# A change to a kernel

A Trainium2 kernel in raw Bass. Each change is traced through the code before it is run; then its result is given, and at the end why.

## The inputs

From the reference program:

~~~python
kernel_name = 'mk_adaln_ffn_d1_seqx_r8_489a11'
~~~

The reference program's inputs, by name, type and shape:

~~~text
x: float32 [8, 128, 256]
cond_2048: float32 [8, 256]
L0_cond_ada_w: float32 [256, 1536]
L0_cond_ada_b: float32 [1536]
L0_cond_qkv_w: float32 [256, 6144]
L0_cond_qkv_b: float32 [6144]
L0_cond_out_w: float32 [2048, 256]
L0_cond_out_b: float32 [256]
L0_cond_ffn_w1: float32 [256, 1024]
L0_cond_ffn_b1: float32 [1024]
L0_cond_ffn_w2: float32 [1024, 256]
L0_cond_ffn_b2: float32 [256]
L0_ffn_W_fc: float32 [1024, 256]
L0_ffn_W_proj: float32 [256, 1024]
~~~

## The kernel

This version passes the check below. Parts that the changes do not touch are left out, as marked.

~~~python
from contextlib import ExitStack
import concourse.bass as bass
from concourse import mybir
F32 = mybir.dt.float32
F32R = mybir.dt.float32r
BF16 = mybir.dt.bfloat16
ALU = mybir.AluOpType
ACT = mybir.ActivationFunctionType
AX = mybir.AxisListType
P = 128
B = 8
D = 256
KD = D // P
H = 16
HG = 4
NG = H // HG
SQ = 4
NQ = B // SQ
TQ = SQ * P
HID = 1024
NC = HID // P
UG = NQ * HG
NU = NG * UG
GROUP = 64
SCALE = float(P) ** -0.5
# ... lines 26 to 29 left out
SHIFT1, SCALE1, GATE1, SHIFT2, SCALE2, GATE2 = (KD * n for n in range(6))
NA = 6 * KD
QB, KB, VB = NA, NA + H, NA + 2 * H
# ... lines 33 to 35 left out
NBIAS = F2B + KD
BQ, BK, BV, BS, BO, BY = 0, 1, 2, 3, 4, 6
def adaln_block(nc, x, cond, ada_w, ada_b, qkv_w, qkv_b, out_w, out_b, ffn_w1, ffn_b1, ffn_w2, ffn_b2,
                w_fc, w_proj, out):
    ctx = ExitStack()
    with ctx:
        def sb(name, shape, dt=F32):
            return ctx.enter_context(nc.sbuf_tensor(name, shape, dt))
        def sem(name):
            return ctx.enter_context(nc.semaphore(name))
# ... lines 46 to 48 left out
        xfull = sb("xfull", [P, KD, TQ])
        x_hi = sb("x_hi", [P, KD, B * P], F32R)
        x_lo = sb("x_lo", [P, KD, B * P], F32R)
        raw_qk = sb("raw_qk", [P, 2 * KD, HG * P])
# ... lines 53 to 55 left out
        wqk_hi = sb("wqk_hi", [P, 2 * KD, HG * P], F32R)
        wqk_lo = sb("wqk_lo", [P, 2 * KD, HG * P], F32R)
        wv_hi = sb("wv_hi", [P, KD, HG * P], F32R)
        wv_lo = sb("wv_lo", [P, KD, HG * P], F32R)
# ... lines 60 to 76 stand in the diff
        o_hi = sb("o_hi", [P, TQ], F32R)
        o_lo = sb("o_lo", [P, TQ], F32R)
        negmax = sb("negmax", [P, 2, SQ])
        nbias = sb("nbias", [P, 2, SQ])
        rowsum = sb("rowsum", [P, 2, SQ])
# ... lines 82 to 94 left out
        bias = sb("bias", [P, NBIAS])
# ... lines 96 to 112 left out
        ada_w2 = xr[:, :, :].rearrange("p (k a) d -> p k (a d)", k=KD)
# ... lines 114 to 118 left out
        w1_chunks, wv_chunks, wo_chunks = (
            tuple(t.rearrange("p (c t) -> p c t", t=TQ) for t in (hi, lo)) for hi, lo in (
# ... lines 121 to 126 stand in the diff
        cond_in, arow_in, bias_in, ada1_in, ada2_in = (
            sem(n) for n in ("cond_in", "arow_in", "bias_in", "ada1_in", "ada2_in"))
        x_in = [sem(f"x{n}_in") for n in range(NQ)]
        wqk0_in = sem("wqk0_in")
        wqk_in, wv_in, wo_in, tern_in = sem("wqk_in"), sem("wv_in"), sem("wo_in"), sem("tern_in")
# ... lines 132 to 137 left out
        mod_a, mod_d, xs_hi, xs_lo = sem("mod_a"), sem("mod_d"), sem("xs_hi"), sem("xs_lo")
        x01_hi, xn0_done, xt0_done = sem("x01_hi"), sem("xn0_done"), sem("xt0_done")
        wqk_h, wqk_l, wv_h, wv_l, wo_h, wo_l = (
            sem(n) for n in ("wqk_h", "wqk_l", "wv_h", "wv_l", "wo_h", "wo_l"))
# ... lines 142 to 149 stand in the diff
            sem(n) for n in ("t_cast", "t_summed", "t_scaled", "t_thrd", "t_cmp", "t_q", "t_done"))
        gated, gt_mm, xr_done, xrt_mm, xrT_done = (
            sem(n) for n in ("gated", "gt_mm", "xr_done", "xrt_mm", "xrT_done"))
# ... lines 153 to 158 left out
        ones_set, root_done, rms_done, eps_set = sem("ones_set"), sem("root_done"), sem("rms_done"), sem("eps_set")
        block = ctx.enter_context(nc.Block())
        qkv_v = qkv_w.rearrange("(k p) (s g n) -> g s p k n", p=P, s=3, g=NG)
        out_v = out_w.rearrange("(g a p) d -> g p a d", g=NG, a=HG)
# ... lines 163 to 183 stand in the diff
            return (o2_hi, o2_lo) if isinstance(i, int) and i == NU - 2 else (o_hi, o_lo)
# ... lines 185 to 191 left out
        def _(sp):
# ... lines 193 to 240 left out
        def _(pool):
# ... lines 242 to 246 left out
            def lo_part(lo, raw, hi, hi_sem, count, lo_sem):
                pool.wait_ge(hi_sem, count)
                nc.gpsimd.tensor_tensor(lo, raw, hi.bitcast(F32), ALU.subtract).then_inc(lo_sem, 1)
            def wv_lo_part(k, count):
                lo_part(wv_lo[:, k, :], raw_v[:, k, :], wv_hi[:, k, :], wv_h, count, wv_l)
            def wqk_lo_part(a, count):
                s = slice(a * P, (a + 1) * P)
                lo_part(wqk_lo[:, :, s], raw_qk[:, :, s], wqk_hi[:, :, s], wqk_h, count, wqk_l)
# ... lines 255 to 279 left out
            def ternary_values(G):
                pool.wait_ge(t_q, G + 1)
                dst = t_w[:, G, :] if isinstance(G, int) else t_w[:, bass.ds(G, 1), :].rearrange("p g n -> p (g n)")
# ... lines 283 to 293 stand in the diff
                if last:
                    for n in W1_AT.get(j, ()):
                        w1_lo_part(n)
                    if j == 5:
                        ternary_signs(G)
                    if j == 6:
                        ternary_values(G)
                        rstd_of(2)
# ... lines 302 to 315 stand in the diff
            pool.wait_ge(xs_lo, KD)
            for k in range(KD):
                wv_lo_part(k, k + 1)
            wqk_lo_part(1, 2)
# ... lines 320 to 329 stand in the diff
                    if j == 1:
# ... lines 331 to 338 left out
        def _(act):
            def hi_part(hi, raw, hi_sem):
                nc.scalar.activation(hi, raw, ACT.Copy).then_inc(hi_sem, 1)
# ... lines 342 to 344 left out
            def wqk_hi_part(a, loaded, loads=wqk_in):
                act.wait_ge(loads, loaded)
                hi_part(wqk_hi[:, :, a * P:(a + 1) * P], raw_qk[:, :, a * P:(a + 1) * P], wqk_h)
            def wo_hi_part(n, loaded):
# ... lines 349 to 355 stand in the diff
                if e >= 1:
                    act.wait_ge(xs_lo, KD * e)
                for s in range(SQ):
                    b = quad * SQ + s
# ... lines 360 to 370 stand in the diff
            def biased_hi(hi, psum, at, ready, count, hi_sem):
                act.wait_ge(ready, count)
                act.nop(nofuse=True)
# ... lines 374 to 382 stand in the diff
                return (G, j - 1) if j else (G - 1, UG - 1)
            def copy_xrT(quad, src):
# ... lines 385 to 388 left out
            def w2_hi_part(n):
                act.wait_ge(w2_in, 16 * (n // 2 + 1))
                hi_part(w2_hi[:, n * TQ:(n + 1) * TQ], raw_w2[:, n % 2 * TQ:(n % 2 + 1) * TQ], w2_h)
# ... lines 392 to 428 stand in the diff
                        nc.scalar.activation(t_bf[:, :], t_raw[:, :, :].rearrange("p a b -> p (a b)"), ACT.Copy).then_inc(t_cast, 1)
                    if j in W2_AT and j != UG - 1:
                        w2_hi_part(W2_AT[j])
                    for n in W1_AT.get(j, ()):
# ... lines 433 to 444 stand in the diff
            nc.scalar.activation(bias[:, 0:NA], bank[6][:, 0:NA], ACT.Copy).then_inc(small_cp, 1)
            wqk_hi_part(0, 32, wqk0_in)
            modulate(0, SHIFT1, SCALE1, bank[0:2])
            for k in range(KD):
                wkeep_v(k, 16)
# ... lines 450 to 469 stand in the diff
            nc.scalar.activation(scratch[:, :], neg_half[:, :], ACT.Gelu)
            o_hi_part(NG - 1, UG - 1)
# ... lines 472 to 551 left out
        def _(dve):
# ... lines 553 to 564 left out
            def normalise(e, src):
# ... lines 566 to 575 left out
                for s in range(SQ):
                    n = e * SQ + s
                    m = nc.vector.tensor_scalar(xn_e[:, s, :], src[:, quad * SQ + s, :], mv[:, n, 0:1], rstd[:, n:n + 1],
                                                ALU.subtract, ALU.mult)
                    if e == 0 and s < SQ - 1:
# ... lines 581 to 587 stand in the diff
                if e:
                    dve.wait_ge(xs_lo, KD * e)
                for s in range(SQ):
                    b = quad * SQ + s
# ... lines 592 to 598 stand in the diff
                    between()
                dve.wait_ge(mod_d, e + 1)
# ... lines 601 to 613 stand in the diff
                    dve.wait_ge(xs_hi, count + k)
                    x_lo_part(quad, k)
            def plain_lo(lo, psum, hi, ready, count, lo_sem):
                dve.wait_ge(ready, count)
                nc.vector.tensor_tensor(lo, psum, hi.bitcast(F32), ALU.subtract).then_inc(lo_sem, 1)
# ... lines 619 to 627 stand in the diff
                nc.vector.scalar_tensor_tensor(out=lo[:, :], in0=bank[BO][:, :], scalar=bias[:, bass.ds(HG * G + VB + j % HG, 1)],
                                               in1=hi[:, :].bitcast(F32), op0=ALU.add, op1=ALU.subtract).then_inc(o_l, 1)
            def before(G, j, n):
                return (G, j - n) if j >= n else (G - 1, UG + j - n)
# ... lines 632 to 660 left out
            def ternary_compare(G, sign):
                dve.wait_ge(t_thrd, G + 1)
                w = t_bf[:, :].rearrange("p (s c) -> p s c", c=GROUP)
                dst = (t_up if sign > 0 else t_dn)[:, :].rearrange("p (s c) -> p s c", c=GROUP)
                nc.vector.scalar_tensor_tensor(out=dst, in0=w, scalar=float(sign), in1=t_thr[:, :].unsqueeze(2).broadcast_to([P, NS, GROUP]),
                                               op0=ALU.mult, op1=ALU.is_gt).then_inc(t_cmp, 1)
            def add_residual(quad):
                dve.wait_ge(gt_mm, quad + 1)
                for n in range(2):
                    s = slice(quad * SQ + 2 * n, quad * SQ + 2 * n + 2)
# ... lines 671 to 679 stand in the diff
                dve.wait_ge(s_mm, i + 1)
                nc.vector.tensor_reduce(negmax[:, j % 2, :], bank[BS][:, :].rearrange("p (s t) -> p s t", s=SQ),
# ... lines 682 to 688 stand in the diff
                if last and j == UG - 2:
                    add_residual(0)
                if last and j == UG - 1:
# ... lines 692 to 713 stand in the diff
            def ada_part(n, c0, c1, s0, src):
# ... lines 715 to 719 left out
                nc.vector.tensor_scalar(ada[:, s0:s0 + KD, :], ada[:, s0:s0 + KD, :], 1.0, None, ALU.add).then_inc(ada_ready, 1)
            ada_part(0, 0, GATE1, SCALE1, bank[5])
            modulate(0, SHIFT1, SCALE1, bank[0:2])
# ... lines 723 to 738 stand in the diff
            def h_lo_part(quad, c):
# ... lines 740 to 856 left out
        @block.tensor
# ... lines 858 to 894 stand in the diff
            def pv(G, j):
                a, quad = j % HG, j // HG
                pe.wait_ge(p_done, UG * G + j + 1)
                if isinstance(G, int) and UG * G + j == NU - 2:
                    pe.wait_ge(o_l, NU - 2)
                pe.wait_ge(v_done, UG * G + SQ * (quad + 1))
                for s in range(SQ):
# ... lines 902 to 952 stand in the diff
            pe.wait_ge(ident_set, 1)
# ... lines 954 to 960 left out
            def ada_product(c0, c1, w, dst):
                at = 0 if w is ada_w1 else GATE1
                for c in range(c0, c1):
                    for k in range(KD):
                        m = nc.tensor.matmul(dst[:, c * B:(c + 1) * B], w[:, k, (c - at) * P:(c - at + 1) * P],
                                             condT[:, k, :], start=k == 0, stop=k == KD - 1)
                m.then_inc(ada_mm, 1)
# ... lines 968 to 1013 left out
            nc.tensor.transpose(bank[4][:, 0:NBIAS - NA], brow, ident[0:NBIAS - NA, 0:NBIAS - NA]).then_inc(small_t, 1)
# ... lines 1015 to 1022 stand in the diff
            pe.wait_ge(mod_a, 2)
            pe.wait_ge(mod_d, 2)
            pe.wait_ge(ada2_in, 16)
# ... lines 1026 to 1039 stand in the diff
                    for c in range(KD):
# ... lines 1041 to 1048 left out
                m.then_inc(xrt_mm, 1)
# ... lines 1050 to 1057 stand in the diff
                if n >= 2:
# ... lines 1059 to 1215 left out
~~~

## The check

Each version is built for the chip and then run in the instruction-level simulator with its race detector on. The run must end, and the outputs must be finite and agree with the reference within bounds. A version can fail by a data race, a semaphore race, a deadlock, NaN or inf, wrong values, a read of memory that it has not written, or a refusal by the build. The simulator fills memory that was never written with NaN and refuses most reads of bytes that still belong to an earlier tile.

## Change 1, to the kernel above

~~~diff
--- before.py
+++ after.py
@@ -60,17 +60,27 @@
         wo_hi = sb("wo_hi", [P, HG, D], F32R)
         wo_lo = sb("wo_lo", [P, HG, D], F32R)
         w1_hi = sb("w1_hi", [P, KD * HID], F32R)
+        w1_lo_at = nc.sbuf_base
         w1_lo = sb("w1_lo", [P, KD * HID], F32R)
+        xc = nc.alloc_sbuf_tensor_at("xc", [P, 4, TQ], F32, offset=w1_lo_at)
         w2_hi = sb("w2_hi", [P, NC * D], F32R)
+        w2_lo_at = nc.sbuf_base
         w2_lo = sb("w2_lo", [P, NC * D], F32R)
+        ws = nc.alloc_sbuf_tensor_at("ws", [P, 4, HG * P], F32, offset=w2_lo_at)
         hid_at = nc.sbuf_base
         hid_hi = sb("hid_hi", [P, NC, TQ], F32R)
         hid_lo = sb("hid_lo", [P, NC, TQ], F32R)
         vals = nc.alloc_sbuf_tensor_at("vals", [P, B, HG * P], F32, offset=hid_at)
-        xn1 = nc.alloc_sbuf_tensor_at("xn1", [P, SQ, D], F32, offset=hid_at + NC * TQ * 4)
+        pairs_at = hid_at + NC * TQ * 4
+        q1T = nc.alloc_sbuf_tensor_at("q1T", [P, HG, TQ], F32, offset=pairs_at)
+        k1T = nc.alloc_sbuf_tensor_at("k1T", [P, HG, TQ], F32, offset=pairs_at + HG * TQ * 4)
+        xn1 = nc.alloc_sbuf_tensor_at("xn1", [P, SQ, D], F32, offset=pairs_at)
+        xq0 = nc.alloc_sbuf_tensor_at("xq0", [P, KD, TQ], F32, offset=pairs_at + 2 * TQ * 4)
         qT = sb("qT", [P, TQ])
         kT = sb("kT", [P, TQ])
+        o2_at = nc.sbuf_base
         o2_hi = sb("o2_hi", [P, TQ], F32R)
+        u3 = nc.alloc_sbuf_tensor_at("u3", [P, TQ], F32, offset=o2_at)
         o2_lo = sb("o2_lo", [P, TQ], F32R)
         prob = sb("prob", [P, 2, SQ, P])
         probT = sb("probT", [P, SQ, P])
@@ -121,6 +131,9 @@
                 (w1_hi[:, :], w1_lo[:, :]),
                 (wv_hi[:, :, :].rearrange("p a b -> p (a b)"), wv_lo[:, :, :].rearrange("p a b -> p (a b)")),
                 (wo_hi[:, :, :].rearrange("p a b -> p (a b)"), wo_lo[:, :, :].rearrange("p a b -> p (a b)"))))
+        xc_hi, xc_lo = (t[:, :].rearrange("p (c t) -> p c t", c=4) for t in (w1_hi, w1_lo))
+        ws_hi, ws_lo = (t[:, :].rearrange("p (c t) -> p c t", c=4) for t in (w2_hi, w2_lo))
+        p1, u2 = xfull[:, 0, :], xfull[:, 1, :]
         w1T = wqk_hi[:, :, :].rearrange("p a b -> p (a b)")
         w2T = wqk_lo[:, :, :].rearrange("p a b -> p (a b)")
         bank = [ctx.enter_context(nc.psum_tensor(f"bank{n}", [P, TQ], F32)) for n in range(8)]
@@ -142,8 +155,12 @@
         w1_h, w1_l, w2_h, w2_l = (sem(n) for n in ("w1_h", "w1_l", "w2_h", "w2_l"))
         q_mm, k_mm, s_mm, t_mm, v_mm, pv_mm, out_mm = (
             sem(n) for n in ("q_mm", "k_mm", "s_mm", "t_mm", "v_mm", "pv_mm", "out_mm"))
-        q_done, k_done, exp_done, p_done, v_done, o_h, o_l = (
-            sem(n) for n in ("q_done", "k_done", "exp_done", "p_done", "v_done", "o_h", "o_l"))
+        exp_done, p_done, v_done, o_h, o_l = (sem(n) for n in ("exp_done", "p_done", "v_done", "o_h", "o_l"))
+        q0_done, k0_done, q1_done, k1_done = (sem(n) for n in ("q0_done", "k0_done", "q1_done", "k1_done"))
+        p1_mm, p2_mm, p3_mm, p4_mm, p5_mm, p6_mm, p7_mm = (sem(f"p{n}_mm") for n in range(1, 8))
+        p1_cp, u2_cp, u3_cp = sem("p1_cp"), sem("u2_cp"), sem("u3_cp")
+        xc_raw, xc_h, xc_l = sem("xc_raw"), sem("xc_h"), sem("xc_l")
+        ws_raw, ws_h, ws_l = sem("ws_raw"), sem("ws_h"), sem("ws_l")
         max_done, nb_done, rinv_done, y_acc = (sem(n) for n in ("max_done", "nb_done", "rinv_done", "y_acc"))
         norm_done = sem("norm_done")
         t_cast, t_summed, t_scaled, t_thrd, t_cmp, t_q, t_done = (
@@ -163,21 +180,27 @@
         w2_v = ffn_w2.rearrange("(n c p) d -> n p c d", n=2, p=P)
         fc_v = w_fc.rearrange("(g n p) d -> g p n d", g=NG, p=P)
         proj_v = w_proj.rearrange("(m p) (g c) -> g p m c", p=P, g=NG)
-        V_AT = {1: (4, 5), 2: (6, 7), 5: (0, 1), 6: (2, 3)}
+        BE = BO + 1
+        PAIR_AT = {4: 0, 0: 1, 1: 2, 2: 3}
+        V_AT = {3: ((4, BQ), (5, BK), (6, BE), (7, BQ)), 5: ((0, BQ), (1, BK)), 6: ((2, BQ),), 7: ((3, BK),)}
+        V_LAST = {3: ((4, BQ), (5, BK)), 4: ((6, BE),), 5: ((7, BE),)}
+        WQK_AT = {3: 0, 5: 1, 7: 2, 0: 3}
         W1_AT = {3: (0, 1), 4: (2, 3)}
         W2_AT = {2: 0, 3: 1, 6: 2, 7: 3}
         ON_SCALAR = (3, 5)
         Y3 = (2, 3, 4, 5, 7, 2, 3, 6)
         V_FIRST = (BV, BO, BO + 1, BY)
-        def v_count(G, j, n):
-            return UG * G + SQ + 2 * {1: 0, 2: 1, 5: 2, 6: 3}[j] + n + 1
-        def group_units(G, js, last=False):
+        def v_count(G, b):
+            return UG * G + (b + 1 if b >= SQ else UG + b + 1)
+        def group_units(G, js):
             for j in js:
-                g, jj = (G, j) if j < UG else (G + 1, j - UG)
-                vs = V_AT.get(jj, ())
-                if last and jj in (5, 6):
-                    vs = ()
-                yield g, jj, vs, not (last and jj == UG - 1)
+                yield (G, j) if j < UG else (G + 1, j - UG)
+        def pair_head(G, j):
+            return (G + 1, 0) if j == 4 else (G, PAIR_AT[j])
+        def head(G, a):
+            return HG * G + a
+        def pair(G, a):
+            return HG * G + a - 1
         def cols(quad, s=None):
             return slice(quad * TQ, (quad + 1) * TQ) if s is None else slice((quad * SQ + s) * P, (quad * SQ + s + 1) * P)
         def head_output(i):
@@ -283,11 +306,33 @@
                 nc.gpsimd.tensor_tensor(dst.rearrange("p (s c) -> p s c", c=GROUP),
                                         t_up[:, :].rearrange("p (s c) -> p s c", c=GROUP),
                                         t_scale[:, :].unsqueeze(2).broadcast_to([P, NS, GROUP]), ALU.mult).then_inc(t_done, 1)
+            def weight_sums(G, a0=0):
+                n = 4 * G
+                s = slice(a0 * P, HG * P)
+                raw = ws
+                pool.wait_ge(wqk_in, 32 * G + 32)
+                nc.gpsimd.tensor_tensor(raw[:, 0, s], raw_qk[:, 2, s], raw_qk[:, 3, s], ALU.add).then_inc(ws_raw, 1)
+                nc.gpsimd.tensor_tensor(raw[:, 2, s], raw_qk[:, 0, s], raw_qk[:, 2, s], ALU.subtract).then_inc(ws_raw, 1)
+                pool.wait_ge(ws_raw, n + 1)
+                nc.gpsimd.tensor_tensor(raw[:, 1, s], raw[:, 0, s], raw_qk[:, 0, s], ALU.subtract).then_inc(ws_raw, 1)
+                pool.wait_ge(ws_raw, n + 3)
+                nc.gpsimd.tensor_tensor(raw[:, 3, s], raw_qk[:, 1, s], raw[:, 1, s], ALU.subtract).then_inc(ws_raw, 1)
+            def ws_lo_part(G, a):
+                s = slice(a * P, (a + 1) * P)
+                lo_part(ws_lo[:, :, s], ws[:, :, s], ws_hi[:, :, s], ws_h, pair(G, a), ws_l)
             def unit(G, j, last=False):
+                if j == 3 and not last:
+                    pool.wait_ge(p3_mm, pair(G, 3))
+                    weight_sums(G + 1)
                 normalise(UG * G + j, j)
                 if j == 0:
                     wqk_lo_part(3, HG * G + 4)
+                    if not isinstance(G, int):
+                        ws_lo_part(G, 3)
                 if j == 1:
+                    if isinstance(G, int):
+                        ws_lo_part(0, 2)
+                        ws_lo_part(0, 3)
                     wo_lo_part(0, 2 * G + 1)
                 if j == 2:
                     wo_lo_part(1, 2 * G + 2)
@@ -302,14 +347,12 @@
                     for n in {2: (0,), 3: (1,), 7: (2, 3)}.get(j, ()):
                         w2_lo_part(n)
                     return
-                if j == 3:
+                if j == 4:
                     for k in range(KD):
                         wv_lo_part(k, KD * G + KD + k + 1)
-                if j == 5:
-                    wqk_lo_part(0, HG * G + HG + 1)
-                    wqk_lo_part(1, HG * G + HG + 2)
-                if j == 6:
-                    wqk_lo_part(2, HG * G + HG + 3)
+                if j in (3, 5, 7):
+                    wqk_lo_part(WQK_AT[j], HG * G + HG + WQK_AT[j] + 1)
+                    ws_lo_part(G + 1, WQK_AT[j])
             rstd_of(0)
             pool.wait_ge(xn_done, 1)
             wqk_lo_part(0, 1)
@@ -320,10 +363,11 @@
             rstd_of(1)
             pool.wait_ge(xn_done, 2)
             wqk_lo_part(2, 3)
+            weight_sums(0, a0=2)
             for j in range(2):
                 unit(0, j)
             with pool.Fori(0, NG - 1) as G:
-                for g, j, _, _ in group_units(G, range(2, UG + 2)):
+                for g, j in group_units(G, range(2, UG + 2)):
                     unit(g, j)
                     if j == 0:
                         ternary_signs(G)
@@ -349,7 +393,7 @@
                 act.wait_ge(wo_in, loaded)
                 hi_part(wo_hi[:, 2 * n:2 * n + 2, :], raw_o[:, 2 * n:2 * n + 2, :], wo_h)
             def modulate(e, shift, scale, src):
-                quad = e % NQ
+                quad, xf = e % NQ, xfull if e else xq0
                 if e:
                     act.wait_ge(xt_done, e)
                 act.wait_ge(ada_ready, 1 if e < NQ else 2)
@@ -360,11 +404,11 @@
                     if e == 0:
                         act.wait_ge(xt0_done, s // 2 + 1)
                         src = bank[6:8] if s > 1 else (bank[BV], bank[BO])
-                    m = nc.scalar.activation(xfull[:, 0, s * P:(s + 1) * P], src[0][:, s * P:(s + 1) * P], ACT.Identity,
+                    m = nc.scalar.activation(xf[:, 0, s * P:(s + 1) * P], src[0][:, s * P:(s + 1) * P], ACT.Identity,
                                              bias=ada[:, shift, b:b + 1], scale=ada[:, scale, b:b + 1])
                 m.then_inc(mod_a, 1)
                 act.wait_ge(mod_a, e + 1)
-                hi_part(x_hi[:, 0, cols(quad)], xfull[:, 0, :], xs_hi)
+                hi_part(x_hi[:, 0, cols(quad)], xf[:, 0, :], xs_hi)
                 if e:
                     act.wait_ge(mod_d, e + 1)
                     hi_part(x_hi[:, 1, cols(quad)], xfull[:, 1, :], xs_hi)
@@ -374,9 +418,36 @@
                 nc.scalar.activation(hi, psum, ACT.Identity, bias=bias[:, bass.ds(at, 1)]).then_inc(hi_sem, 1)
             def keep_v(b, count, src=BV):
                 act.wait_ge(v_mm, count)
+                act.nop(nofuse=True)
                 nc.scalar.activation(vals[:, b, :], bank[src][:, :], ACT.Copy).then_inc(v_done, 1)
-            def keep_q(G, j):
-                biased_hi(qT[:, :], bank[BQ][:, :], HG * G + QB + j % HG, q_mm, UG * G + j + 1, q_done)
+            def keep_k0(a, count):
+                biased_hi(kT[:, :], bank[BK][:, :], (HG * (NG - 1) if a == HG - 1 else 0) + KB + a, k_mm, count, k0_done)
+            def copy_p1(G, a):
+                act.wait_ge(p1_mm, pair(G, a))
+                act.nop(nofuse=True)
+                nc.scalar.activation(p1, bank[BQ][:, :], ACT.Copy).then_inc(p1_cp, 1)
+            def copy_u2(G, a):
+                act.wait_ge(p6_mm, pair(G, a))
+                act.nop(nofuse=True)
+                nc.scalar.activation(u2, bank[BQ][:, :], ACT.Copy).then_inc(u2_cp, 1)
+            def copy_u3(G, a):
+                act.wait_ge(p7_mm, pair(G, a))
+                act.nop(nofuse=True)
+                nc.scalar.activation(u3[:, :], bank[BQ][:, :], ACT.Copy).then_inc(u3_cp, 1)
+            def pair_k0(G, a):
+                biased_hi(kT[:, :], bank[BQ][:, :], HG * G + KB + a, p4_mm, pair(G, a), k0_done)
+            def ws_hi_part(G, a):
+                s = slice(a * P, (a + 1) * P)
+                act.wait_ge(ws_raw, 4 * G + 4)
+                act.nop(nofuse=True)
+                hi_part(ws_hi[:, :, s], ws[:, :, s], ws_h)
+            def exps(i, j, seqs):
+                for s in seqs:
+                    e = nc.scalar.activation(prob[:, j % 2, s, :], bank[BS][:, s * P:(s + 1) * P], ACT.Exp,
+                                             bias=nbias[:, j % 2, s:s + 1], scale=SCALE,
+                                             accum_out=rowsum[:, j % 2, s:s + 1])
+                if SQ - 1 in seqs:
+                    e.then_inc(exp_done, 1)
             def o_hi_part(G, j):
                 biased_hi(head_output(UG * G + j)[0][:, :], bank[BO][:, :], HG * G + VB + j % HG, pv_mm, UG * G + j + 1, o_h)
             def before(G, j):
@@ -392,37 +463,49 @@
             def keep_p(i):
                 act.wait_ge(t_mm, i + 1)
                 nc.scalar.activation(probT[:, :, :].rearrange("p s t -> p (s t)"), bank[BV][:, :], ACT.Copy).then_inc(p_done, 1)
-            def unit(G, j, vs, more, last=False):
+            def unit(G, j, last=False):
                 i = UG * G + j
+                pair_unit = j in PAIR_AT and not last
                 if last and j >= UG - 2:
                     keep_p(i - 1)
+                if pair_unit:
+                    copy_p1(*pair_head(G, j))
                 act.wait_ge(nb_done, i + 1)
-                for s in range(SQ):
-                    e = nc.scalar.activation(prob[:, j % 2, s, :], bank[BS][:, s * P:(s + 1) * P], ACT.Exp,
-                                             bias=nbias[:, j % 2, s:s + 1], scale=SCALE,
-                                             accum_out=rowsum[:, j % 2, s:s + 1])
-                e.then_inc(exp_done, 1)
-                if more:
-                    G1, j1 = (G, j + 1) if j < UG - 1 else (G + 1, 0)
-                    keep_q(G1, j1)
+                exps(i, j, range(2))
+                if pair_unit:
+                    copy_u2(*pair_head(G, j))
+                exps(i, j, range(2, SQ))
+                if pair_unit:
+                    copy_u3(*pair_head(G, j))
+                if last and j == 2:
+                    keep_k0(HG - 1, 5)
                 if j == 0:
                     wqk_hi_part(3, 32 * G + 32)
                 if j == 1:
                     wo_hi_part(0, 16 * G + 16)
                 if j == 2:
                     wo_hi_part(1, 16 * G + 16)
+                if pair_unit:
+                    pair_k0(*pair_head(G, j))
+                vs = (V_LAST if last else V_AT).get(j, ())
+                for n, (b, src) in enumerate(vs):
+                    if n == len(vs) // 2 and not (last and len(vs) == 1):
+                        o_hi_part(*before(G, j))
+                    keep_v(b, v_count(G, b), src)
+                if not vs or (last and len(vs) == 1):
+                    o_hi_part(*before(G, j))
+                if j == 0:
+                    ws_hi_part(G, 3)
                 if not last:
                     if j == 2:
                         act.wait_ge(tern_in, 32 * G + 32)
                         nc.scalar.activation(t_bf[:, :], t_raw[:, :, :].rearrange("p a b -> p (a b)"), ACT.Copy).then_inc(t_cast, 1)
-                    if j == 3:
+                    if j == 4:
                         for k in range(KD):
                             wkeep_v(k, 16 * G + 32)
-                    if j == 5:
-                        wqk_hi_part(0, 32 * G + 64)
-                        wqk_hi_part(1, 32 * G + 64)
-                    if j == 6:
-                        wqk_hi_part(2, 32 * G + 64)
+                    if j in (3, 5, 7):
+                        wqk_hi_part(WQK_AT[j], 32 * G + 64)
+                        ws_hi_part(G + 1, WQK_AT[j])
                 else:
                     if j == 2:
                         act.wait_ge(tern_in, 32 * NG)
@@ -433,12 +516,6 @@
                         act.wait_ge(w1_in, 16)
                         s = slice(n * TQ, (n + 1) * TQ)
                         hi_part(w1_hi[:, s], raw_w1[:, s], w1_h)
-                if vs:
-                    keep_v(vs[0], v_count(G, j, 0))
-                if not (isinstance(i, int) and i == 0):
-                    o_hi_part(*before(G, j))
-                if vs:
-                    keep_v(vs[1], v_count(G, j, 1), BQ)
             act.wait_ge(small_t, 1)
             nc.scalar.activation(condT[:, :, :], bank[7][:, 0:KD * B].rearrange("p (k b) -> p k b", k=KD), ACT.Copy).then_inc(small_cp, 1)
             act.wait_ge(small_t, 2)
@@ -450,20 +527,35 @@
             act.wait_ge(small_t, 3)
             nc.scalar.activation(bias[:, NA:NBIAS], bank[4][:, 0:NBIAS - NA], ACT.Copy).then_inc(small_cp, 1)
             act.wait_ge(small_cp, 3)
-            keep_q(0, 0)
             wqk_hi_part(1, 32)
+            keep_k0(0, 1)
             wqk_hi_part(2, 32)
             keep_v(0, 1)
-            unit(0, 0, (), True)
+            act.wait_ge(nb_done, 1)
+            exps(0, 0, range(SQ))
+            keep_k0(1, 2)
+            wqk_hi_part(3, 32)
             modulate(1, SHIFT1, SCALE1, bank[6:8])
             for b in range(1, SQ):
                 keep_v(b, b + 1, V_FIRST[b])
-            unit(0, 1, V_AT[1], True)
+            act.wait_ge(nb_done, 2)
+            exps(1, 1, range(SQ))
+            for n in range(2):
+                act.wait_ge(xc_raw, 4)
+                hi_part(xc_hi[:, 2 * n:2 * n + 2, :], xc[:, 2 * n:2 * n + 2, :], xc_h)
+            ws_hi_part(0, 2)
+            ws_hi_part(0, 3)
+            o_hi_part(0, 0)
+            wo_hi_part(0, 16)
+            copy_p1(0, 2)
+            copy_u2(0, 2)
+            copy_u3(0, 2)
+            pair_k0(0, 2)
             with act.Fori(0, NG - 1) as G:
-                for g, j, vs, more in group_units(G, range(2, UG + 2)):
-                    unit(g, j, vs, more)
-            for g, j, vs, more in group_units(NG - 1, range(2, UG), last=True):
-                unit(g, j, vs, more, last=True)
+                for g, j in group_units(G, range(2, UG + 2)):
+                    unit(g, j)
+            for j in range(2, UG):
+                unit(NG - 1, j, last=True)
             modulate(2, SHIFT2, SCALE2, bank[0:2])
             keep_p(NU - 1)
             act.wait_ge(half_set, 1)
@@ -581,7 +673,7 @@
                         m.then_inc(xn0_done, 1)
                 m.then_inc(xn_done, 1)
             def modulate(e, shift, scale, src, between=None):
-                quad = e % NQ
+                quad, xf = e % NQ, xfull if e else xq0
                 if e:
                     dve.wait_ge(xt_done, e)
                 dve.wait_ge(ada_ready, 1 if e < NQ else 2)
@@ -592,7 +684,7 @@
                     if e == 0:
                         dve.wait_ge(xt0_done, s // 2 + 1)
                         src = bank[6:8] if s > 1 else (bank[BV], bank[BO])
-                    m = nc.vector.tensor_scalar(xfull[:, 1, s * P:(s + 1) * P], src[1][:, s * P:(s + 1) * P],
+                    m = nc.vector.tensor_scalar(xf[:, 1, s * P:(s + 1) * P], src[1][:, s * P:(s + 1) * P],
                                                 ada[:, scale + 1, b:b + 1], ada[:, shift + 1, b:b + 1], ALU.mult, ALU.add)
                 m.then_inc(mod_d, 1)
                 if between:
@@ -601,13 +693,13 @@
                 if e:
                     split_lo(quad, KD * e)
                 else:
-                    nc.vector.tensor_copy(x_hi[:, 1, cols(quad)], xfull[:, 1, :]).then_inc(x01_hi, 1)
+                    nc.vector.tensor_copy(x_hi[:, 1, cols(quad)], xf[:, 1, :]).then_inc(x01_hi, 1)
                     dve.wait_ge(x01_hi, 1)
-                    x_lo_part(quad, 1)
+                    x_lo_part(quad, 1, xf)
                     dve.wait_ge(xs_hi, 1)
-                    x_lo_part(quad, 0)
-            def x_lo_part(quad, k):
-                nc.vector.tensor_tensor(x_lo[:, k, cols(quad)], xfull[:, k, :], x_hi[:, k, cols(quad)].bitcast(F32),
+                    x_lo_part(quad, 0, xf)
+            def x_lo_part(quad, k, xf=xfull):
+                nc.vector.tensor_tensor(x_lo[:, k, cols(quad)], xf[:, k, :], x_hi[:, k, cols(quad)].bitcast(F32),
                                         ALU.subtract).then_inc(xs_lo, 1)
             def split_lo(quad, count):
                 for k in range(KD):
@@ -619,9 +711,44 @@
             def keep_p(i):
                 dve.wait_ge(t_mm, i + 1)
                 nc.vector.tensor_copy(probT[:, :, :].rearrange("p s t -> p (s t)"), bank[BV][:, :]).then_inc(p_done, 1)
-            def keep_k(G, j):
-                dve.wait_ge(k_mm, UG * G + j + 1)
-                nc.vector.tensor_scalar(kT[:, :], bank[BK][:, :], bias[:, bass.ds(HG * G + KB + j % HG, 1)], None, ALU.add).then_inc(k_done, 1)
+            def biased(dst, src, at, done):
+                nc.vector.tensor_scalar(dst, src, bias[:, at:at + 1], None, ALU.add).then_inc(done, 1)
+            def keep_q0(a, G, count):
+                dve.wait_ge(q_mm, count)
+                biased(qT[:, :], bank[BQ][:, :], HG * G + QB + a, q0_done)
+            def keep_qk1(a, G, count, q_src, k_src):
+                dve.wait_ge(q_mm, count)
+                biased(q1T[:, a, :], bank[q_src][:, :], HG * G + QB + a, q1_done)
+                dve.wait_ge(k_mm, count)
+                biased(k1T[:, a, :], bank[k_src][:, :], HG * G + KB + a, k1_done)
+            def joined(dst, src, at, part, done):
+                nc.vector.scalar_tensor_tensor(out=dst, in0=src, scalar=bias[:, bass.ds(at, 1)], in1=part,
+                                               op0=ALU.add, op1=ALU.add).then_inc(done, 1)
+            def pair_q0(G, a):
+                dve.wait_ge(p1_cp, pair(G, a))
+                dve.wait_ge(p2_mm, pair(G, a))
+                joined(qT[:, :], bank[BK][:, :], HG * G + QB + a, p1, q0_done)
+            def pair_k1(G, a):
+                dve.wait_ge(u3_cp, pair(G, a))
+                dve.wait_ge(p5_mm, pair(G, a))
+                joined(k1T[:, a, :], bank[BE][:, :], HG * G + KB + a, u3[:, :], k1_done)
+            def pair_q1(G, a):
+                dve.wait_ge(p3_mm, pair(G, a))
+                joined(q1T[:, a, :], bank[BE][:, :], HG * G + QB + a, u2, q1_done)
+            def x_sums():
+                raw = xc
+                nc.vector.tensor_tensor(raw[:, 0, :], xfull[:, 0, :], xq0[:, 0, :], ALU.subtract).then_inc(xc_raw, 1)
+                nc.vector.tensor_tensor(raw[:, 2, :], xfull[:, 1, :], xfull[:, 0, :], ALU.subtract).then_inc(xc_raw, 1)
+                dve.wait_ge(xc_raw, 1)
+                nc.vector.tensor_tensor(raw[:, 1, :], xfull[:, 1, :], raw[:, 0, :], ALU.subtract).then_inc(xc_raw, 1)
+                dve.wait_ge(xc_raw, 3)
+                nc.vector.tensor_tensor(raw[:, 3, :], xq0[:, 1, :], raw[:, 1, :], ALU.subtract).then_inc(xc_raw, 1)
+            def x_sums_lo():
+                for n in range(2):
+                    c = slice(2 * n, 2 * n + 2)
+                    dve.wait_ge(xc_h, n + 1)
+                    nc.vector.tensor_tensor(xc_lo[:, c, :], xc[:, c, :], xc_hi[:, c, :].bitcast(F32),
+                                            ALU.subtract).then_inc(xc_l, 1)
             def o_lo_part(G, j):
                 hi, lo = head_output(UG * G + j)
                 dve.wait_ge(o_h, UG * G + j + 1)
@@ -671,9 +798,10 @@
                     m = nc.vector.tensor_tensor(xr[:, s, :].rearrange("p s d -> p (s d)"), bank[BO + 1 - n][:, :],
                                                 xt[:, s, :].rearrange("p s d -> p (s d)"), ALU.add)
                 m.then_inc(xr_done, 1)
-            def unit(G, j, vs, more, last=False):
+            def unit(G, j, last=False):
                 i = UG * G + j
-                first = isinstance(i, int) and i == 0
+                first, second = (isinstance(i, int) and i == n for n in range(2))
+                pair_unit = j in PAIR_AT and not last and not first and not second
                 end = last and j >= UG - 2
                 if end:
                     o_lo_part(*before(G, j, 2))
@@ -682,7 +810,7 @@
                                         axis=AX.X, op=ALU.max, negate=True).then_inc(max_done, 1)
                 dve.wait_ge(max_done, i + 1)
                 nc.vector.tensor_scalar(nbias[:, j % 2, :], negmax[:, j % 2, :], SCALE, None, ALU.mult).then_inc(nb_done, 1)
-                if (not isinstance(i, int) or i >= 2) and not end:
+                if not first and not second and not end:
                     o_lo_part(*before(G, j, 2))
                 if not first and not end:
                     keep_p(i - 1)
@@ -692,22 +820,31 @@
                     normalise(2, xr)
                 if first:
                     normalise(1, xt)
+                if pair_unit:
+                    pair_q0(*pair_head(G, j))
                 dve.wait_ge(exp_done, i + 1)
                 nc.vector.reciprocal(rinv[:, j % 2, :], rowsum[:, j % 2, :]).then_inc(rinv_done, 1)
-                if more:
-                    G1, j1 = (G, j + 1) if j < UG - 1 else (G + 1, 0)
-                    keep_k(G1, j1)
+                if pair_unit:
+                    pair_k1(*pair_head(G, j))
+                if first:
+                    keep_q0(1, 0, 2)
+                if last and j == 2:
+                    keep_q0(HG - 1, NG - 1, 5)
+                if last and j == UG - 2:
+                    keep_qk1(HG - 1, NG - 1, 6, BQ, BK)
                 if j == 5:
                     accumulate(i - 2, G, 0, last)
-                if j == 1 and not (isinstance(G, int) and G == 0):
+                if j == 1 and not second:
                     accumulate(i - 2, G - 1, 1)
                 if last and j == UG - 2:
                     dve.wait_ge(xr_done, 1)
                     stats_of(2, xr)
                 if j == (2 if last else 3):
                     ternary_scale(G, free=last)
-                if j in ((3, 4) if last else (4, 7)):
-                    ternary_compare(G, -1 if j == (4 if last else 7) else 1)
+                if j in (3, 4):
+                    ternary_compare(G, 1 if j == 3 else -1)
+                if pair_unit:
+                    pair_q1(*pair_head(G, j))
             dve.wait_ge(x_in[0], 16)
             stats_of(0, xt)
             normalise(0, xt)
@@ -723,16 +860,23 @@
             dve.wait_ge(x_in[1], 16)
             stats_of(1, xt)
             dve.wait_ge(small_cp, 3)
-            keep_k(0, 0)
-            unit(0, 0, (), True)
+            keep_q0(0, 0, 1)
+            unit(0, 0)
             modulate(1, SHIFT1, SCALE1, bank[6:8])
-            unit(0, 1, V_AT[1], True)
+            x_sums()
+            unit(0, 1)
+            keep_qk1(0, 0, 3, BQ, BK)
+            keep_qk1(1, 0, 4, BE, BY)
+            x_sums_lo()
+            pair_q0(0, 2)
+            pair_k1(0, 2)
             ada_part(1, GATE1, NA, SCALE2, bank[7])
+            pair_q1(0, 2)
             with dve.Fori(0, NG - 1) as G:
-                for g, j, vs, more in group_units(G, range(2, UG + 2)):
-                    unit(g, j, vs, more)
-            for g, j, vs, more in group_units(NG - 1, range(2, UG), last=True):
-                unit(g, j, vs, more, last=True)
+                for g, j in group_units(G, range(2, UG + 2)):
+                    unit(g, j)
+            for j in range(2, UG):
+                unit(NG - 1, j, last=True)
             o_lo_part(NG - 1, UG - 2)
             modulate(2, SHIFT2, SCALE2, bank[0:2])
             o_lo_part(NG - 1, UG - 1)
@@ -858,37 +1002,66 @@
         def _(pe):
             def split_mm(dst, terms, start=True, stop=True):
                 for n, (ah, al, bh, bl) in enumerate(terms):
-                    nc.tensor.matmul(dst, ah, bh, start=start and n == 0, stop=False)
-                    nc.tensor.matmul(dst, ah, bl, start=False, stop=False)
-                    m = nc.tensor.matmul(dst, al, bh, start=False, stop=stop and n == len(terms) - 1)
+                    nc.tensor.matmul(dst, ah, bh, start=start and n == 0, stop=False, skip_group_check=True)
+                    nc.tensor.matmul(dst, ah, bl, start=False, stop=False, skip_group_check=True)
+                    m = nc.tensor.matmul(dst, al, bh, start=False, stop=stop and n == len(terms) - 1, skip_group_check=True)
                 return m
             def project(dst, qk, a, quad):
                 return split_mm(dst[:, :], [(wqk_hi[:, qk * KD + k, a * P:(a + 1) * P], wqk_lo[:, qk * KD + k, a * P:(a + 1) * P],
                                              x_hi[:, k, cols(quad)], x_lo[:, k, cols(quad)]) for k in range(KD)])
-            def qk_products(G, j, between=None):
-                a, quad = j % HG, j // HG
+            def qk_products(a, G, quad, banks=(BQ, BK), between=None):
                 pe.wait_ge(wqk_l, HG * G + a + 1)
-                project(bank[BQ], 0, a, quad).then_inc(q_mm, 1)
+                project(bank[banks[0]], 0, a, quad).then_inc(q_mm, 1)
                 if between:
                     between()
-                project(bank[BK], 1, a, quad).then_inc(k_mm, 1)
+                project(bank[banks[1]], 1, a, quad).then_inc(k_mm, 1)
+            def product(dst, w, n, a, x, c, start=False):
+                s = slice(a * P, (a + 1) * P)
+                wh, wl = ((wqk_hi, wqk_lo), (ws_hi, ws_lo))[w == "sum"]
+                if x == "sum":
+                    bh, bl = xc_hi[:, c, :], xc_lo[:, c, :]
+                else:
+                    bh, bl = x_hi[:, c[0], cols(c[1])], x_lo[:, c[0], cols(c[1])]
+                return split_mm(bank[dst][:, :], [(wh[:, n, s], wl[:, n, s], bh, bl)], start=start)
+            def pair_p1(G, a):
+                pe.wait_ge(wqk_l, head(G, a) + 1)
+                pe.wait_ge(q1_done, head(G, a))
+                pe.wait_ge(k1_done, head(G, a))
+                product(BQ, "raw", 0, a, "raw", (0, 0), start=True).then_inc(p1_mm, 1)
+            def pair_p2(G, a):
+                product(BK, "raw", 1, a, "raw", (1, 0), start=True).then_inc(p2_mm, 1)
+            def pair_p6(G, a):
+                pe.wait_ge(ws_l, pair(G, a))
+                pe.wait_ge(p1_cp, pair(G, a))
+                product(BQ, "sum", 1, a, "sum", 1).then_inc(p6_mm, 1)
+            def pair_p5(G, a):
+                product(BE, "sum", 0, a, "sum", 0, start=True).then_inc(p5_mm, 1)
+            def pair_p7(G, a):
+                pe.wait_ge(u2_cp, pair(G, a))
+                product(BQ, "sum", 2, a, "sum", 2).then_inc(p7_mm, 1)
+            def pair_p4(G, a):
+                pe.wait_ge(u3_cp, pair(G, a))
+                product(BQ, "raw", 3, a, "sum", 3).then_inc(p4_mm, 1)
+            def pair_p3(G, a):
+                pe.wait_ge(k1_done, head(G, a) + 1)
+                product(BE, "sum", 3, a, "raw", (1, 1)).then_inc(p3_mm, 1)
             def v_block(G, b, dst=BV):
                 pe.wait_ge(wv_l, KD * G + KD)
                 split_mm(bank[dst][:, :], [(x_hi[:, k, b * P:(b + 1) * P], x_lo[:, k, b * P:(b + 1) * P],
                                            wv_hi[:, k, :], wv_lo[:, k, :]) for k in range(KD)]).then_inc(v_mm, 1)
-            def scores(i, first):
-                pe.wait_ge(q_done, i + 1)
-                pe.wait_ge(k_done, i + 1)
-                if not first:
-                    pe.wait_ge(exp_done, i)
+            def scores(G, j):
+                a, quad = j % HG, j // HG
+                q, k = (q1T[:, a, :], k1T[:, a, :]) if quad else (qT[:, :], kT[:, :])
+                pe.wait_ge(q1_done if quad else q0_done, head(G, a) + 1)
+                pe.wait_ge(k1_done if quad else k0_done, head(G, a) + 1)
+                if not (isinstance(G, int) and UG * G + j == 0):
+                    pe.wait_ge(exp_done, UG * G + j)
                 for s in range(SQ):
                     t = slice(s * P, (s + 1) * P)
-                    m = nc.tensor.matmul(bank[BS][:, t], qT[:, t], kT[:, t], start=True, stop=True)
+                    m = nc.tensor.matmul(bank[BS][:, t], q[:, t], k[:, t], start=True, stop=True)
                 m.then_inc(s_mm, 1)
-            def transpose_p(i, j, blocks=None):
+            def transpose_p(i, j):
                 pe.wait_ge(norm_done, i + 1)
-                if blocks is not None:
-                    pe.wait_ge(v_done, blocks)
                 for s in range(SQ):
                     m = nc.tensor.transpose(bank[BV][:, s * P:(s + 1) * P], prob[:, j % 2, s, :], ident[:, :])
                 m.then_inc(t_mm, 1)
@@ -902,51 +1075,95 @@
                     b, h = quad * SQ + s, slice(a * P, (a + 1) * P)
                     m = nc.tensor.matmul(bank[BO][:, s * P:(s + 1) * P], vals[:, b, h], probT[:, s, :], start=True, stop=True)
                 m.then_inc(pv_mm, 1)
+            def out_half(G, j, c):
+                a, quad = j % HG, j // HG
+                if c == 0:
+                    pe.wait_ge(o_l, UG * G + j + 1)
+                    pe.wait_ge(wo_l, 2 * G + 1 + a // 2)
+                    if a == 0:
+                        pe.wait_ge(y_acc, NQ * G + quad + 1)
+                hi, lo = head_output(UG * G + j)
+                m = split_mm(bank[BY + c][:, :], [(wo_hi[:, a, c * P:(c + 1) * P], wo_lo[:, a, c * P:(c + 1) * P],
+                                                   hi[:, :], lo[:, :])], start=a == 0, stop=a == HG - 1)
+                if c == KD - 1:
+                    m.then_inc(out_mm, 1)
             def out_product(G, j):
-                a, quad = j % HG, j // HG
-                pe.wait_ge(o_l, UG * G + j + 1)
-                pe.wait_ge(wo_l, 2 * G + 1 + a // 2)
-                if a == 0:
-                    pe.wait_ge(y_acc, NQ * G + quad + 1)
-                hi, lo = head_output(UG * G + j)
                 for c in range(KD):
-                    m = split_mm(bank[BY + c][:, :], [(wo_hi[:, a, c * P:(c + 1) * P], wo_lo[:, a, c * P:(c + 1) * P],
-                                                       hi[:, :], lo[:, :])], start=a == 0, stop=a == HG - 1)
-                m.then_inc(out_mm, 1)
+                    out_half(G, j, c)
             def before(G, j, n):
                 return (G, j - n) if j >= n else (G - 1, UG + j - n)
-            def unit(G, j, vs, more, extra=None):
-                i = UG * G + j
-                known = isinstance(i, int)
-                blocks = UG * G + SQ + {2: 2, 3: 4, 6: 6, 7: 8}[j] if j in ((2, 3) if known and G == NG - 1 else (2, 3, 6, 7)) else None
-                scores(i, known and i == 0)
-                if not known or i >= 1:
-                    transpose_p(i - 1, (j - 1) % 2, None if blocks is None else blocks - 1)
-                if more:
-                    if blocks is not None:
-                        pe.wait_ge(v_done, blocks)
-                    qk_products(*((G, j + 1) if j < UG - 1 else (G + 1, 0)), between=extra)
-                if known and i == NU - 1:
-                    out_product(*before(G, j, 2))
-                    pv(*before(G, j, 1))
+            def pair_unit(G, j):
+                i, (g, a) = UG * G + j, pair_head(G, j)
+                scores(G, j)
+                if j == 4:
+                    pe.wait_ge(v_done, v_count(G, 7))
+                if j == 0:
+                    pe.wait_ge(v_done, v_count(G - 1, 3))
+                pair_p1(g, a)
+                transpose_p(i - 1, (j - 1) % 2)
+                pair_p2(g, a)
+                pair_p6(g, a)
+                pair_p5(g, a)
+                out_half(*before(G, j, 2), 0)
+                pair_p7(g, a)
+                out_half(*before(G, j, 2), 1)
+                pair_p4(g, a)
+                pv(*before(G, j, 1))
+                pair_p3(g, a)
+            def value_unit(G, j):
+                i, VG = UG * G + j, G if j == 3 else G + 1
+                scores(G, j)
+                transpose_p(i - 1, (j - 1) % 2)
+                if j == 3:
+                    pe.wait_ge(q1_done, head(G, 3) + 1)
+                if j == 5:
+                    pe.wait_ge(q0_done, head(G + 1, 0) + 1)
+                    pe.wait_ge(k0_done, head(G + 1, 0) + 1)
+                if j > 5:
+                    pe.wait_ge(v_done, v_count(G, j - 6))
+                first, *others = V_AT[j]
+                v_block(VG, *first)
+                out_product(*before(G, j, 2))
+                if j == 3:
+                    v_block(VG, *others.pop(0))
+                pv(*before(G, j, 1))
+                for b, dst in others:
+                    if b == 7:
+                        pe.wait_ge(v_done, v_count(G, 4))
+                    v_block(VG, b, dst)
+            def unit(G, j):
+                if j in PAIR_AT:
+                    pair_unit(G, j)
+                else:
+                    value_unit(G, j)
+            def last_unit(j, extra=None):
+                G, i = NG - 1, UG * (NG - 1) + j
+                scores(G, j)
+                transpose_p(i - 1, (j - 1) % 2)
+                if j == 2:
+                    qk_products(HG - 1, G, 0)
+                if j == 3:
+                    v_block(G, 4, BQ)
+                if j == 4:
+                    pe.wait_ge(q1_done, head(G, 2) + 1)
+                    v_block(G, 6, BE)
+                if j == 5:
+                    pe.wait_ge(v_done, v_count(G, 6))
+                    v_block(G, 7, BE)
+                if j == UG - 2:
+                    pe.wait_ge(v_done, v_count(G, 5))
+                    qk_products(HG - 1, G, 1, between=extra)
+                out_product(*before(G, j, 2))
+                if j == 3:
+                    v_block(G, 5, BK)
+                if j == UG - 2:
+                    pe.wait_ge(xr_done, 1)
+                pv(*before(G, j, 1))
+                if j == UG - 1:
                     transpose_x(2, bank[0:2])
                     pe.wait_ge(exp_done, NU)
                     transpose_xr(0, (bank[BO + 1], bank[BS]))
                     transpose_p(i, j % 2)
-                    return
-                VG = G + 1 if j in (5, 6) else G
-                if not known or i >= 2:
-                    out_product(*before(G, j, 2))
-                if vs:
-                    pe.wait_ge(p_done, i)
-                    v_block(VG, vs[0])
-                if extra:
-                    pe.wait_ge(xr_done, 1)
-                if not known or i >= 1:
-                    pv(*before(G, j, 1))
-                if vs:
-                    pe.wait_ge(q_done, i + 2)
-                    v_block(VG, vs[1], BQ)
             def keep_awake(n):
                 for _ in range(n):
                     nc.tensor.transpose(bank[BS][:, 0:P], ident[:, :], ident[:, :])
@@ -1015,8 +1232,8 @@
             project(bank[BK], 1, 0, 0).then_inc(k_mm, 1)
             first_values()
             pe.wait_ge(small_cp, 3)
-            scores(0, True)
-            qk_products(0, 1)
+            scores(0, 0)
+            qk_products(1, 0, 0)
             transpose_x(1, bank[6:8])
             v_block(0, 1, V_FIRST[1])
             v_block(0, 2, V_FIRST[2])
@@ -1026,14 +1243,27 @@
             ada_product(GATE1, GATE1 + 2, ada_w2, bank[7])
             v_block(0, 3, V_FIRST[3])
             ada_product(GATE1 + 2, GATE1 + 4, ada_w2, bank[7])
-            pe.wait_ge(v_done, 1)
-            unit(0, 1, V_AT[1], True)
-            for c in range(GATE1 + 4, NA, 2):
-                ada_product(c, c + 2, ada_w2, bank[7])
+            scores(0, 1)
+            transpose_p(0, 0)
+            pe.wait_ge(xs_lo, 2 * KD)
+            qk_products(0, 0, 1)
+            pv(0, 0)
+            qk_products(1, 0, 1, (BE, BY))
+            pe.wait_ge(xc_l, 2)
+            pe.wait_ge(ws_l, pair(0, 2))
+            pair_p1(0, 2)
+            pair_p2(0, 2)
+            pair_p5(0, 2)
+            pair_p6(0, 2)
+            ada_product(GATE1 + 4, GATE1 + 6, ada_w2, bank[7])
+            pair_p7(0, 2)
+            ada_product(GATE1 + 6, GATE1 + 8, ada_w2, bank[7])
+            pair_p4(0, 2)
+            pair_p3(0, 2)
             pe.wait_ge(ada_ready, 2)
             with pe.Fori(0, NG - 1) as G:
-                for g, j, vs, more in group_units(G, range(2, UG + 2)):
-                    unit(g, j, vs, more)
+                for g, j in group_units(G, range(2, UG + 2)):
+                    unit(g, j)
             def transpose_y(quad):
                 pe.wait_ge(gated, quad + 1)
                 for s in range(SQ):
@@ -1050,8 +1280,8 @@
             def transpose_y0():
                 pe.wait_ge(o_l, NU - 3)
                 transpose_y(0)
-            for g, j, vs, more in group_units(NG - 1, range(2, UG), last=True):
-                unit(g, j, vs, more, extra=transpose_y0 if j == UG - 2 else None)
+            for j in range(2, UG):
+                last_unit(j, extra=transpose_y0 if j == UG - 2 else None)
             out_product(NG - 1, UG - 2)
             def ffn1(quad, c):
                 n = NC * quad + c
~~~

### Trace

1. Inventory, in diff order.
- Allocations: xc aliases w1_lo, ws aliases w2_lo, q1T/k1T/xn1/xq0 sit at `pairs_at` (hid_lo), u3 sits on o2_hi, p1/u2 on xfull.
- Semaphores: q_done/k_done become q0/k0/q1/k1_done, with p1..p7_mm, copy, xc and ws semaphores added.
- Tables and helpers: BE = bank 5, V_AT, V_LAST, WQK_AT, `pair`, `head`.
- Pool: weight_sums, ws_lo_part, moved wv/wqk parts.
- ACT: xq0 in modulate, keep_k0, the PSUM copies, split exps, new prologue.
- DVE: q0/qk1/pair joins, x_sums, ternary_compare moved to units 3 and 4.
- PE: seven products per head, out_half, pair/value/last units, new prologue.

2. Algebra. Let A11, A12, A21, A22 be raw_qk 0..3, B11/B21 quad 0, and B12/B22 quad 1. ws0 = A21+A22, ws1 = ws0-A11, ws2 = A11-A21, ws3 = A12-ws1. xc0 = B12-B11, xc1 = B22-xc0, xc2 = B22-B12, xc3 = B21-xc1. Then q0 = P1+P2 (p1 plus BK). q1 = P1+P6+P5+P3 (u2 plus BE). k1 = P1+P6+P7+P5 (u3 plus BE before P3). k0 = P1+P6+P7+P4 (BQ). With xc3 in that sign, +P4 is right, so all four match Winograd's form.

3. Do the PSUM flags support that accumulation? BQ starts only at P1; P6, P7 and P4 use start=False. BE starts at P5, and P3 adds. `stop=True` midway has no effect on the bits: the Trainium skill's PSUM page says last_mm changes nothing and that a synchronised read within a group is allowed. Other products go to other banks, so no start clears BQ or BE midway.

4. Reads between accumulations. P6 waits p1_cp, P7 waits u2_cp, P4 waits u3_cp, and P3 waits `k1_done, head(G, a) + 1`. Each evacuation finishes before the next write to its bank.

5. Counts. pair(0,2)=1, pair(0,3)=2, pair(1,0)=3. Fori trip G issues (G,3), (G+1,0), (G+1,1), (G+1,2); the total is 1+12=13=pair(3,2). q0_done is 2 direct + 13 + 1 = 16 = head(3,3)+1, and q1_done, k0_done and k1_done give the same. q_mm and k_mm reach 1,2,3,4,5,6, matching the direct waits (1,2), (3,4), 5, 6.

6. Bank reuse on BQ and BK. Unit 4 reuses them after `v_count(G, 7)`, and unit 0 after `v_count(G-1, 3)`. In units 1 and 2 the preceding pair's BQ read is k0_done, awaited by scores of that same head. BK's q0 read precedes q1_done on DVE, awaited in pair_p1. Unit 3 waits q1_done head(G,3)+1, scores(G,3) having waited k0_done. Its second BQ block (b=7) waits v_count(G,4). Unit 5 waits q0/k0_done; units 6 and 7 wait for blocks 0 and 1. All are ordered.

7. Last group. Unit 2 projects head 3; scores(3,3) waits for both copies, then v4 and v5 take BQ and BK. v6 takes BE after q1_done 15, and v7 after v6 is kept. Unit 6 waits v5 before BQ/BK. transpose_y0 waits o_l 29, which includes pv(3,4), which waited for all eight v blocks. pv(3,5) waits xr_done. transpose_x(2) follows scores(3,7), which waited q1_done/k1_done 16.

8. The removed `pe.wait_ge(v_done, 1)` protected BV before transpose_p(0). Is it now open? scores(0,1) waits exp_done 1, and on ACT exps(0,0) follows keep_v(0,1). That edge replaces it. BO and BE: pv(0,0) waits v_done 4 before BO is written and before BE/BY take products. BY's k product is read before k1_done 2, awaited in pair_p1(0,2); bank 7 is covered by ada_ready 2 ahead of the loop.

9. xfull aliases. copy_p1(0,2) could clobber xfull while x_sums reads it. P1 is issued after xc_l 2, which DVE raises after x_sums, so p1_mm orders it. Later, p1, u2 and u3 are rewritten only after a P1 that waited the previous q1_done and k1_done.

10. pairs_at. xn1 covers bytes 0..4095, i.e. q1T heads 0 and 1; xq0 covers 4096..8191, heads 2 and 3. q1T[0] is written after q_mm 3, later than transpose_x(1) on PE. q1T[2] follows x_sums on DVE and mod_a/xs_hi reads. k1T ends at 16384 bytes, exactly hid_lo's size. vals fills hid_hi exactly.

11. q1T/qT WAR in the loop. pair(G+1,0) runs in unit (G,4), whose scores read q1T[0] before P5 and P3, and joins wait those. Heads 1..3 are rewritten in the next group's units 0..2, after scores 5..7. qT and kT writes follow P2/P4, issued after the current scores.

12. ws in place. ACT reads raw, then Pool waits ws_h and writes lo over the same slice. weight_sums(G+1) rewrites everything, but waits p3_mm pair(G,3), the last product of that group, which itself needed ws_l. Inside, reads of raw[0] and raw[1] wait n+1 and n+3. xc is likewise ordered by xc_raw 1, 3, 4 and xc_h. Only slices 2 and 3 are formed for group 0, and only heads 2 and 3 read them. FFN writes of w1/w2 halves begin in last units 2 and 3, after PE's final pair product in unit (3,1), through s_mm/nb_done or w2_h.

13. Weight overwrites. wqk slice 0 is rewritten in unit 3, 1 in 5, 2 in 7, 3 in next 0; their readers ran in earlier units. wv is rewritten at ACT unit 4, after keep_v(7). The SP reload of raw_qk is in omitted lines; if it waits for the fourth wqk_l, weight_sums has already run on Pool ahead of wqk_lo_part(3).

14. Deadlock walk, prologue. Pool unit(0,0) waits wqk_h 4; ACT gives it after keep_k0(1,2), fed by PE after scores(0,0). DVE keep_p(0) needs transpose_p(0), issued before qk_products(0,0,1). ACT o_hi_part(0,0) needs pv(0,0), which needs p_done 1 and v_done 4, both earlier. ws_lo follows normalise(1), which needs rinv 2, available. P3 waits k1_done 3; pair_k1 sits before ada_part on DVE. No cycle.

15. Deadlock, loop. In unit 1 DVE's accumulate waits out_half 1, issued before P4; pair_k1 was already done, so P3 proceeds. In unit 3 Pool waits p3_mm of unit 2 before normalising, which PE reaches independently. ACT unit 3 keeps 4, 5, o_hi, 6, 7, in PE order; units 5, 6, 7 match too. Last unit 3 issues v5 before pv while ACT takes o_hi before keep 5; PE does not wait on v5 there.

16. Ternary. t_dn and t_up are overwritten at units 4 and 3; Pool's previous reads occur in units 0 and 1, and norm_done of unit 2 reaches DVE through t_mm. ternary_scale's body is omitted.

17. Legality. Joins read one PSUM and one SBUF tensor and write fp32 SBUF. Pool's new operations touch only SBUF. Every partition start is 0. Plain allocations do not grow; about 18 semaphores are added.

18. Weighing. No printed line opens a race or cycle. The riskiest access is weight_sums overwriting ws_lo, closed by `pool.wait_ge(p3_mm, pair(G, 3))`. Residual risk lies in omitted SP waits and aliases. The forecast is that the version passes.

Verdict before the run: it passes the check (chance of passing: 80 in 100).

### Result

The version passed the check. It also gave the right result on a Trainium2 chip.

## Why change 1 passed

A near version deadlocked:

~~~text
DeadlockException: Deadlock detected!
simulate(): machine quiescent with 44 timeline(s) still parked — deadlock:
  core 0 I-140: parked on SemWait { wait: SyncWait { sync_type: semaphore, id: 216, ant_name: Some("fin"), wait_mode: sem_ge_imm, wait_value: Some(1), wait_reg: None }, receive_overhead_ns: 0 }
  core 0 I-1531: parked on SemWait { wait: SyncWait { sync_type: semaphore, id: 156, ant_name: Some("o_h"), wait_mode: sem_ge_imm, wait_value: Some(29), wait_reg: None }, receive_overhead_ns: 7 }
[cut]
~~~

From that version to this one:

~~~diff
--- before.py
+++ after.py
@@ -490,8 +490,8 @@
                 vs = (V_LAST if last else V_AT).get(j, ())
                 for n, (b, src) in enumerate(vs):
-                    if n == len(vs) // 2:
+                    if n == len(vs) // 2 and not (last and len(vs) == 1):
                         o_hi_part(*before(G, j))
                     keep_v(b, v_count(G, b), src)
-                if not vs:
+                if not vs or (last and len(vs) == 1):
                     o_hi_part(*before(G, j))
                 if j == 0:
~~~

The weak place is the last group's unit 5, where `V_LAST` holds one block, `5: ((7, BE),)`. `pv(3, 4)` belongs to quad 1 and waits `v_done` for 24 + 4·2 = 32. The 32nd increment is `keep_v(7)`, since `v_count(3, 7)` is 32.

With one entry, `len(vs) // 2` is 0. The near version therefore ran `o_hi_part(3, 4)` before `keep_v(7)`. That part waits `pv_mm` 29, which only `pv(3, 4)` raises. ScalarE takes its queue in order, so `keep_v(7)` stays behind the wait, `v_done` stays at 31 and TensorE stops in `pv(3, 4)`.

The message agrees. A timeline is parked on `o_h` at 29, the wait of `o_lo_part(3, 4)` on VectorE. The ScalarE and TensorE entries are likely among those cut.

The lines `and not (last and len(vs) == 1)` and `if not vs or (last and len(vs) == 1):` put `keep_v(7)` first. Its own need, `v_mm` 32, comes from `v_block(G, 7, BE)`, issued before that `pv`. Unit 4 could take either order, because `pv(3, 3)` is quad 0 and needs only `v_done` 28. The rule comes from the code's waits and the in-order ScalarE queue on the skill page.

The trace in hindsight. The forecast was right, but the trace did not close the place where the near version hung. Step 15 walks the last group only at unit 3, "ACT takes o_hi before keep 5", which is safe because `pv(3, 2)` needs `v_done` 28. It never orders `keep_v(7)` against `o_hi_part(3, 4)`. Step 7 holds the needed fact, that `pv(3,4)` "waited for all eight v blocks", but uses it only for bank reuse.

One clause of step 15 is false: "units 5, 6, 7 match too" holds for unit 5 only. In units 6 and 7 `V_AT` holds one block, so ScalarE takes `o_hi_part` before `keep_v`, while TensorE issues the `v_block` before `pv`. That is harmless there, because `pv(G, 5)` and `pv(G, 6)` need only `v_done` 8G + 8, reached in unit 3, but it is the same one-entry split that hung the last group's unit 5. The counts hold. Recounted: 13 pairs, 16 for each of the four done counts, `v_done` 32, and 20 added less 2 removed semaphores, giving 18.

Steps 13 and 16 rested on left-out lines (the reload of `raw_qk`, the body of `ternary_scale`). The passing run settles those doubts for the simulator.

To carry over. When a change alters how many blocks an in-order engine copies in a unit, evaluate the split index for each list length, including one, and check that no copy sits behind a wait whose producer needs that copy's count.
